# Per-tile epilogue (CIN output, three top layers) moved from VectorE to ScalarE, with the final accumulation split and interleaved with the top layers on TensorE

A Trainium2 kernel in raw Bass, reviewed for correctness before it was run.

## The reference

~~~python
import numpy as np
import jax
import jax.numpy as jnp
def _softmax(x, axis=-1):
    return jax.nn.softmax(x, axis=axis)
def _gelu(x):
    return jax.nn.gelu(x, approximate=True)
def _silu(x):
    return jax.nn.silu(x)
def _sigmoid(x):
    return jax.nn.sigmoid(x)
def _layernorm(x, axis=-1, eps=1e-05):
    m = jnp.mean(x, axis=axis, keepdims=True)
    v = jnp.var(x, axis=axis, keepdims=True)
    return (x - m) / jnp.sqrt(v + eps)
def _scatter_add(tgt, idx, src, axis=0):
    return tgt.at[idx].add(src)
def _segment_sum(src, seg, n):
    return jax.ops.segment_sum(src, seg, n)
kernel_name = 'mk_dlrm_tower_d1_rec_r8_67a9bd'
def setup_inputs(seed: int=0):
    np.random.seed(seed)
    _w = jnp.asarray
    def _rec_inputs():
        import jax
        import jax.numpy as jnp
        _tk = jax.random.key(seed)
        dense_ctx = jax.random.normal(jax.random.fold_in(_tk, 190), (512, 16), jnp.float32)
        ids = jnp.stack([jax.random.randint(jax.random.fold_in(_tk, 200 + f), (512,), 0, v, jnp.int32) for f, v in enumerate([1250, 1000, 12500, 12500, 125000, 1000, 125000, 12500, 125000, 1000, 1250, 12500, 12500, 1000, 1000, 125000, 125000, 1250, 125000, 1000, 12500, 1250, 12500, 12500, 1250, 1000])], axis=1)
        tbl_0 = 0.05 * jax.random.normal(jax.random.fold_in(_tk, 500 + 0), (1250, 32), jnp.float32)
        tbl_1 = 0.05 * jax.random.normal(jax.random.fold_in(_tk, 500 + 1), (1000, 32), jnp.float32)
        tbl_2 = 0.05 * jax.random.normal(jax.random.fold_in(_tk, 500 + 2), (12500, 32), jnp.float32)
        tbl_3 = 0.05 * jax.random.normal(jax.random.fold_in(_tk, 500 + 3), (12500, 32), jnp.float32)
        tbl_4 = 0.05 * jax.random.normal(jax.random.fold_in(_tk, 500 + 4), (125000, 32), jnp.float32)
        tbl_5 = 0.05 * jax.random.normal(jax.random.fold_in(_tk, 500 + 5), (1000, 32), jnp.float32)
        tbl_6 = 0.05 * jax.random.normal(jax.random.fold_in(_tk, 500 + 6), (125000, 32), jnp.float32)
        tbl_7 = 0.05 * jax.random.normal(jax.random.fold_in(_tk, 500 + 7), (12500, 32), jnp.float32)
        tbl_8 = 0.05 * jax.random.normal(jax.random.fold_in(_tk, 500 + 8), (125000, 32), jnp.float32)
        tbl_9 = 0.05 * jax.random.normal(jax.random.fold_in(_tk, 500 + 9), (1000, 32), jnp.float32)
        tbl_10 = 0.05 * jax.random.normal(jax.random.fold_in(_tk, 500 + 10), (1250, 32), jnp.float32)
        tbl_11 = 0.05 * jax.random.normal(jax.random.fold_in(_tk, 500 + 11), (12500, 32), jnp.float32)
        tbl_12 = 0.05 * jax.random.normal(jax.random.fold_in(_tk, 500 + 12), (12500, 32), jnp.float32)
        tbl_13 = 0.05 * jax.random.normal(jax.random.fold_in(_tk, 500 + 13), (1000, 32), jnp.float32)
        tbl_14 = 0.05 * jax.random.normal(jax.random.fold_in(_tk, 500 + 14), (1000, 32), jnp.float32)
        tbl_15 = 0.05 * jax.random.normal(jax.random.fold_in(_tk, 500 + 15), (125000, 32), jnp.float32)
        tbl_16 = 0.05 * jax.random.normal(jax.random.fold_in(_tk, 500 + 16), (125000, 32), jnp.float32)
        tbl_17 = 0.05 * jax.random.normal(jax.random.fold_in(_tk, 500 + 17), (1250, 32), jnp.float32)
        tbl_18 = 0.05 * jax.random.normal(jax.random.fold_in(_tk, 500 + 18), (125000, 32), jnp.float32)
        tbl_19 = 0.05 * jax.random.normal(jax.random.fold_in(_tk, 500 + 19), (1000, 32), jnp.float32)
        tbl_20 = 0.05 * jax.random.normal(jax.random.fold_in(_tk, 500 + 20), (12500, 32), jnp.float32)
        tbl_21 = 0.05 * jax.random.normal(jax.random.fold_in(_tk, 500 + 21), (1250, 32), jnp.float32)
        tbl_22 = 0.05 * jax.random.normal(jax.random.fold_in(_tk, 500 + 22), (12500, 32), jnp.float32)
        tbl_23 = 0.05 * jax.random.normal(jax.random.fold_in(_tk, 500 + 23), (12500, 32), jnp.float32)
        tbl_24 = 0.05 * jax.random.normal(jax.random.fold_in(_tk, 500 + 24), (1250, 32), jnp.float32)
        tbl_25 = 0.05 * jax.random.normal(jax.random.fold_in(_tk, 500 + 25), (1000, 32), jnp.float32)
        _rk = jax.random.fold_in(_tk, 7)
        W_top1 = 0.0606339 * jax.random.normal(jax.random.fold_in(_tk, 801), (272, 512), jnp.float32)
        W_top2 = 0.0441942 * jax.random.normal(jax.random.fold_in(_tk, 802), (512, 256), jnp.float32)
        W_top3 = 0.0625 * jax.random.normal(jax.random.fold_in(_tk, 803), (256, 1), jnp.float32)
        b_top1 = jnp.zeros((512,), jnp.float32)
        b_top2 = jnp.zeros((256,), jnp.float32)
        return (dense_ctx, ids, tbl_0, tbl_1, tbl_2, tbl_3, tbl_4, tbl_5, tbl_6, tbl_7, tbl_8, tbl_9, tbl_10, tbl_11, tbl_12, tbl_13, tbl_14, tbl_15, tbl_16, tbl_17, tbl_18, tbl_19, tbl_20, tbl_21, tbl_22, tbl_23, tbl_24, tbl_25, W_top1, b_top1, W_top2, b_top2, W_top3)
    dense_ctx, ids, tbl_0, tbl_1, tbl_2, tbl_3, tbl_4, tbl_5, tbl_6, tbl_7, tbl_8, tbl_9, tbl_10, tbl_11, tbl_12, tbl_13, tbl_14, tbl_15, tbl_16, tbl_17, tbl_18, tbl_19, tbl_20, tbl_21, tbl_22, tbl_23, tbl_24, tbl_25, W_top1, b_top1, W_top2, b_top2, W_top3 = _rec_inputs()
    def _L0_rec_setup():
        import jax, jax.numpy as jnp
        import numpy as np
        M_FIELDS = 26
        H1 = 128
        H2 = 128
        BATCH = 256
        EMB_K = 32
        def _cin_layer(x_prev, x0, W, b):
            return jnp.einsum('bik,bjk,hij->bhk', x_prev, x0, W) + b[None, :, None]
        key = jax.random.key(seed)
        k0, k1, k2, k3, k4 = jax.random.split(key, 5)
        inputs = jax.random.normal(k0, (BATCH, M_FIELDS, EMB_K), dtype=jnp.float32)
        W1 = jax.random.normal(k1, (H1, M_FIELDS, M_FIELDS), dtype=jnp.float32) * 0.05
        b1 = jax.random.normal(k2, (H1,), dtype=jnp.float32) * 0.05
        W2 = jax.random.normal(k3, (H2, H1, M_FIELDS), dtype=jnp.float32) * 0.05
        b2 = jax.random.normal(k4, (H2,), dtype=jnp.float32) * 0.05
        return {'inputs': inputs, 'W1': W1, 'b1': b1, 'W2': W2, 'b2': b2}
    _L0_rec_all = _L0_rec_setup()
    _L0_rec_in = {k: v for k, v in _L0_rec_all.items() if k in ('W1', 'b1', 'W2', 'b2')}
    del _L0_rec_all
    return {'dense_ctx': dense_ctx, 'ids': ids, 'tbl_0': tbl_0, 'tbl_1': tbl_1, 'tbl_2': tbl_2, 'tbl_3': tbl_3, 'tbl_4': tbl_4, 'tbl_5': tbl_5, 'tbl_6': tbl_6, 'tbl_7': tbl_7, 'tbl_8': tbl_8, 'tbl_9': tbl_9, 'tbl_10': tbl_10, 'tbl_11': tbl_11, 'tbl_12': tbl_12, 'tbl_13': tbl_13, 'tbl_14': tbl_14, 'tbl_15': tbl_15, 'tbl_16': tbl_16, 'tbl_17': tbl_17, 'tbl_18': tbl_18, 'tbl_19': tbl_19, 'tbl_20': tbl_20, 'tbl_21': tbl_21, 'tbl_22': tbl_22, 'tbl_23': tbl_23, 'tbl_24': tbl_24, 'tbl_25': tbl_25, 'W_top1': W_top1, 'b_top1': b_top1, 'W_top2': W_top2, 'b_top2': b_top2, 'W_top3': W_top3, 'L0_rec_W1': _L0_rec_in['W1'], 'L0_rec_b1': _L0_rec_in['b1'], 'L0_rec_W2': _L0_rec_in['W2'], 'L0_rec_b2': _L0_rec_in['b2']}
def reference(dense_ctx, ids, tbl_0, tbl_1, tbl_2, tbl_3, tbl_4, tbl_5, tbl_6, tbl_7, tbl_8, tbl_9, tbl_10, tbl_11, tbl_12, tbl_13, tbl_14, tbl_15, tbl_16, tbl_17, tbl_18, tbl_19, tbl_20, tbl_21, tbl_22, tbl_23, tbl_24, tbl_25, W_top1, b_top1, W_top2, b_top2, W_top3, L0_rec_W1, L0_rec_b1, L0_rec_W2, L0_rec_b2):
    import jax
    import jax.numpy as jnp
    def _L0_rec_ref(inputs, W1, b1, W2, b2):
        import jax, jax.numpy as jnp
        import numpy as np
        M_FIELDS = 26
        H1 = 128
        H2 = 128
        BATCH = 256
        EMB_K = 32
        def _cin_layer(x_prev, x0, W, b):
            return jnp.einsum('bik,bjk,hij->bhk', x_prev, x0, W) + b[None, :, None]
        x1 = _cin_layer(inputs, inputs, W1, b1)
        x2 = _cin_layer(x1, inputs, W2, b2)
        res = jnp.concatenate([x1, x2], axis=1)
        return jnp.sum(res, axis=-1)
    e = jnp.stack([tbl_0[ids[:, 0]], tbl_1[ids[:, 1]], tbl_2[ids[:, 2]], tbl_3[ids[:, 3]], tbl_4[ids[:, 4]], tbl_5[ids[:, 5]], tbl_6[ids[:, 6]], tbl_7[ids[:, 7]], tbl_8[ids[:, 8]], tbl_9[ids[:, 9]], tbl_10[ids[:, 10]], tbl_11[ids[:, 11]], tbl_12[ids[:, 12]], tbl_13[ids[:, 13]], tbl_14[ids[:, 14]], tbl_15[ids[:, 15]], tbl_16[ids[:, 16]], tbl_17[ids[:, 17]], tbl_18[ids[:, 18]], tbl_19[ids[:, 19]], tbl_20[ids[:, 20]], tbl_21[ids[:, 21]], tbl_22[ids[:, 22]], tbl_23[ids[:, 23]], tbl_24[ids[:, 24]], tbl_25[ids[:, 25]]], axis=1)
    z = _L0_rec_ref(e, L0_rec_W1, L0_rec_b1, L0_rec_W2, L0_rec_b2)
    z = z.reshape(z.shape[0], -1)
    h = jnp.concatenate([z, dense_ctx], axis=1)
    h = jnp.maximum(h @ W_top1 + b_top1, 0.0)
    h = jnp.maximum(h @ W_top2 + b_top2, 0.0)
    y = h @ W_top3
    return y
_drawn_inputs = setup_inputs
def setup_inputs(seed=0):
    import zlib
    import numpy as np
    out = dict(_drawn_inputs(seed))
    spreads = {'b_top1': (0.0, 2.0), 'b_top2': (0.0, 0.8)}
    factors = {'tbl_0': 8.0,
     'tbl_1': 8.0,
     'tbl_2': 8.0,
     'tbl_3': 8.0,
     'tbl_4': 8.0,
     'tbl_5': 8.0,
     'tbl_6': 8.0,
     'tbl_7': 8.0,
     'tbl_8': 8.0,
     'tbl_9': 8.0,
     'tbl_10': 8.0,
     'tbl_11': 8.0,
     'tbl_12': 8.0,
     'tbl_13': 8.0,
     'tbl_14': 8.0,
     'tbl_15': 8.0,
     'tbl_16': 8.0,
     'tbl_17': 8.0,
     'tbl_18': 8.0,
     'tbl_19': 8.0,
     'tbl_20': 8.0,
     'tbl_21': 7.843,
     'tbl_22': 8.0,
     'tbl_23': 8.0,
     'tbl_24': 8.0,
     'tbl_25': 8.0,
     'L0_rec_W1': 7.989,
     'L0_rec_W2': 4.2,
     'dense_ctx': 5.94}
    for name, (base, spread) in spreads.items():
        noise = np.random.default_rng([zlib.crc32(name.encode()), seed]).standard_normal(out[name].shape)
        drawn = base * np.exp(spread * noise) if base else spread * noise
        out[name] = jnp.asarray(drawn.astype(out[name].dtype))
    for name, factor in factors.items():
        out[name] = (out[name] * factor).astype(out[name].dtype)
    return out
~~~

## The kernel before

This version passed the check below.

~~~python
import concourse.bass as bass
from concourse import mybir
from contextlib import ExitStack
def dlrm_cin_tower(nc, x, out):
    fp32 = mybir.dt.float32
    i32 = mybir.dt.int32
    ALU = mybir.AluOpType
    ACT = mybir.ActivationFunctionType
    P = 128
    B, F = x["ids"].shape
    K = x["tbl_0"].shape[1]
    H = x["L0_rec_W1"].shape[0]
    DC = x["dense_ctx"].shape[1]
    O1 = x["W_top2"].shape[0]
    O2 = x["W_top3"].shape[0]
    T = B // P
    Q = P // K
    NG = P // Q
    HF = F // 2
    OFF = HF * (HF - 1) // 2
    NP = HF + OFF
    ONE = NP
    EF = NP + 1
    MA = EF + F
    PB = MA
    NS = MA + NP
    DB = NP + 1
    DX = DB + NP
    ND = DX + HF * HF
    GP = 4
    NB = NG // GP
    RING = 4
    JG = -(-F // 4)
    W_AT_ONCE = 4
    C1, C2 = O1 // P, O2 // P
    PARTS = [0, HF, F - 6, F - 2, F]
    NPART = len(PARTS) - 1
    def off(y):
        return HF + y * (y - 1) // 2
    ctx = ExitStack()
    with ctx:
        def sb(name, shape, dt=fp32):
            return ctx.enter_context(nc.sbuf_tensor(name, shape, dt))
        def sem(name):
            return ctx.enter_context(nc.semaphore(name))
        idx = sb("idx", [P, T, F], i32)
        E = sb("E", [P, T, F, K])
        late = sb("late", [P, NS * NG + 2 * JG * P + 2 * (2 + C1 + C2) * P])
        taken = [0]
        def part(n):
            taken[0] += n * P
            return late[:, taken[0] - n * P:taken[0]].rearrange("p (n b) -> p n b", b=P)
        D = late[:, 0:F * ND].rearrange("p (j n) -> p j n", n=ND)
        PT1 = late[:, 0:NS * NG].rearrange("p (s g) -> p s g", g=NG)
        taken[0] = NS * NG
        PT = [sb("PT0", [P, NS, NG]), PT1]
        BD = [sb(f"BD{i}", [P, NG, Q * F]) for i in range(2)]
        CA = [sb(f"CA{i}", [P, F, P]) for i in range(2)]
        CB = [sb(f"CB{i}", [P, F, P]) for i in range(2)]
        G4 = [part(JG) for i in range(2)]
        w1 = sb("w1", [H, F, F])
        w2 = CA[1][:, :, :].rearrange("p a b -> p (a b)").rearrange("p (m j) -> p m j", j=F)
        w2T = CB[1]
        S = sb("S", [H, ND])
        VA = sb("VA", [NP + 1, F, H])
        VB = sb("VB", [NP, F, H])
        W1G = sb("W1G", [4 * F, JG, H])
        ident = sb("ident", [P, P])
        wt1 = sb("wt1", [P, 2, O1])
        wt1d = sb("wt1d", [DC, O1])
        wt2 = sb("wt2", [P, C1, O2])
        wt3 = sb("wt3", [P, C2])
        bt1 = sb("bt1", [P, C1])
        bt2 = sb("bt2", [P, C2])
        b12 = sb("b12", [P, 2])
        b12k = sb("b12k", [P, 2])
        dn = sb("dn", [P, T, DC])
        dT = sb("dT", [DC, T, P])
        z = [part(2) for i in range(2)]
        h1 = [part(C1) for i in range(2)]
        h2 = [part(C2) for i in range(2)]
        y = sb("y", [1, T, P])
        bank = [ctx.enter_context(nc.psum_tensor(f"bank{i}", [P, 512], fp32)) for i in range(8)]
        ids_in, w1_in, w2_in, b12_in, b1_in = sem("ids_in"), sem("w1_in"), sem("w2_in"), sem("b12_in"), sem("b1_in")
        top_in, dn_in = sem("top_in"), sem("dn_in")
        gathered = [[sem(f"gathered{t}_{p}") for p in range(len(PARTS) - 1)] for t in range(T)]
        ident_zero, ident_ok = sem("ident_zero"), sem("ident_ok")
        s_ready = sem("s_ready")
        bd_zero = sem("bd_zero")
        prep_ps = sem("prep_ps")
        prep_sb = sem("prep_sb")
        sym_ok = sem("sym_ok")
        chain = sem("chain")
        e_ok = sem("e_ok")
        bd_ok = sem("bd_ok")
        pair_ok = sem("pair_ok")
        c_ps = sem("c_ps")
        c_sb = sem("c_sb")
        g_in = [sem(f"g_in{i}") for i in range(2)]
        f_done = sem("f_done")
        z_ok = sem("z_ok")
        l1_ps, l1_ok = sem("l1_ps"), sem("l1_ok")
        l2_ps, l2_ok = sem("l2_ps"), sem("l2_ok")
        l3_ps, y_ok, y_out = sem("l3_ps"), sem("y_ok"), sem("y_out")
        prep = ([("w2T", j) for j in range(0, F, W_AT_ONCE)] + [("d", 0)] + [("D", j) for j in range(F)]
                + [("w1", s) for s in range(0, JG, W_AT_ONCE)])
        prep_late = [("VA", j) for j in range(0, F, W_AT_ONCE)] + [("VB", j) for j in range(0, F, W_AT_ONCE)]
        N_W2T = -(-F // W_AT_ONCE)
        UNITS = 2 * NB
        def prep_bank(n):
            return bank[4 + n % RING]
        def g_rows(s):
            return min(4, F - 4 * s)
        block = ctx.enter_context(nc.Block())
        @block.sync
        def _(sp):
            sp.dma_start(idx[:, :, :], x["ids"].rearrange("(t p) f -> p t f", p=P)).then_inc(ids_in, 16)
            sp.dma_start(w2[:, :, :], x["L0_rec_W2"][:, :, :]).then_inc(w2_in, 16)
            sp.dma_start(w1[:, :, :], x["L0_rec_W1"][:, :, :]).then_inc(w1_in, 16)
            b1c = x["L0_rec_b1"].rearrange("(h o) -> h o", o=1)
            b2c = x["L0_rec_b2"].rearrange("(h o) -> h o", o=1)
            sp.dma_start(S[:, NP:NP + 1], b1c).then_inc(b1_in, 16)
            sp.dma_start(b12[:, 0:1], b1c).then_inc(b12_in, 16)
            sp.dma_start(b12[:, 1:2], b2c).then_inc(b12_in, 16)
            sp.dma_start(dn[:, :, :], x["dense_ctx"].rearrange("(t p) c -> p t c", p=P)).then_inc(dn_in, 16)
            sp.dma_start(wt1[:, :, :], x["W_top1"][0:2 * P, :].rearrange("(c p) o -> p c o", p=P)).then_inc(top_in, 16)
            sp.dma_start(wt1d[:, :], x["W_top1"][2 * P:, :]).then_inc(top_in, 16)
            sp.dma_start(wt2[:, :, :], x["W_top2"].rearrange("(p c) o -> p c o", c=C1)).then_inc(top_in, 16)
            sp.dma_start(wt3[:, :], x["W_top3"].rearrange("(p c) o -> p (c o)", c=C2)).then_inc(top_in, 16)
            sp.dma_start(bt1[:, :], x["b_top1"].rearrange("(p c) -> p c", c=C1)).then_inc(top_in, 16)
            sp.dma_start(bt2[:, :], x["b_top2"].rearrange("(p c) -> p c", c=C2)).then_inc(top_in, 16)
            for t in range(T):
                sp.wait_ge(c_sb, UNITS * t + NB)
                if t == 0:
                    sp.wait_ge(prep_ps, len(prep) + len(prep_late))
                if t >= 2:
                    sp.wait_ge(f_done, t - 1)
                for q in range(4):
                    n = len(range(q, F, 4))
                    sp.dma_start(G4[t % 2][q * F:(q + 1) * F, 0:n, :],
                                 CA[t % 2][EF:EF + F, q::4, :]).then_inc(g_in[t % 2], 16)
            sp.wait_ge(y_ok, T)
            sp.dma_start(out.rearrange("b o -> o b"), y[:, :, :].rearrange("o t p -> o (t p)")).then_inc(y_out, 16)
            sp.wait_ge(y_out, 16)
        @block.gpsimd
        def _(pool):
            nc.gpsimd.memset(ident[:, :], 0.0).then_inc(ident_zero, 1)
            pool.wait_ge(ident_zero, 1)
            nc.gpsimd.affine_select(out=ident[:, :], in_=ident[:, :], compare_op=ALU.not_equal, fill=1.0, base=0,
                                    pattern=[[-1, P]], channel_multiplier=1).then_inc(ident_ok, 1)
            pool.wait_ge(ids_in, 16)
            for t in range(T):
                for p, (lo, hi) in enumerate(zip(PARTS, PARTS[1:])):
                    for f in range(lo, hi):
                        pool.indirect_dma_start(
                            out=E[:, t, f, :], out_offset=None, in_=x[f"tbl_{f}"][:, :],
                            in_offset=bass.IndirectOffsetOnAxis(ap=idx[:, t, f:f + 1], axis=0),
                        ).then_inc(gathered[t][p], 16)
        @block.vector
        def _(dve):
            links = [0]
            def link(ins):
                links[0] += 1
                ins.then_inc(chain, 1)
                dve.wait_ge(chain, links[0])
            for i in range(2):
                last = nc.vector.memset(BD[i][:, :, :], 0.0)
            last.then_inc(bd_zero, 1)
            dve.wait_ge(w1_in, 16)
            wf = w1[:, :, :].rearrange("p i j -> p (i j)")
            for half, base in ((0, 0), (HF, DB)):
                d0 = half * (F + 1)
                nc.vector.tensor_copy(S[:, base:base + HF], wf[:, d0:d0 + (HF - 1) * (F + 1) + 1:F + 1])
                for n in range(1, HF):
                    nc.vector.tensor_tensor(S[:, base + off(n):base + off(n) + n], w1[:, half:half + n, half + n],
                                            w1[:, half + n, half:half + n], ALU.add)
            nc.vector.tensor_tensor(S[:, DX:].rearrange("p (a b) -> p a b", b=HF), w1[:, 0:HF, HF:],
                                    w1[:, HF:, 0:HF].rearrange("p b a -> p a b"), ALU.add).then_inc(s_ready, 1)
            dve.wait_ge(b12_in, 32)
            nc.vector.tensor_scalar(b12k[:, :], b12[:, :], float(K), None, ALU.mult)
            def pairs(t):
                buf = PT[t % 2]
                if t == 1:
                    dve.wait_ge(prep_ps, len(prep) + len(prep_late))
                if t >= 2:
                    dve.wait_ge(c_ps, UNITS * (t - 1))
                if t < 2:
                    nc.vector.memset(buf[:, ONE, :], 1.0)
                for p, (lo, hi) in enumerate(zip(PARTS, PARTS[1:])):
                    dve.wait_ge(gathered[t][p], 16 * (hi - lo))
                    nc.vector.transpose(buf[:, EF + lo:EF + hi, :].rearrange("p f g -> p (f g)"),
                                        E[:, t, lo:hi, :].rearrange("p f k -> p (f k)")).then_inc(e_ok, 1)
                    dve.wait_ge(e_ok, t * NPART + p + 1)
                    first, base = (EF, 0) if hi <= HF else (EF + HF, PB)
                    a, b = (lo, hi) if hi <= HF else (lo - HF, hi - HF)
                    e = buf[:, first:first + HF, :]
                    last = nc.vector.tensor_tensor(buf[:, base + a:base + b, :], e[:, a:b, :], e[:, a:b, :], ALU.mult)
                    for n in range(max(a, 1), b):
                        last = nc.vector.tensor_tensor(buf[:, base + off(n):base + off(n) + n, :], e[:, 0:n, :],
                                                       e[:, n:n + 1, :].to_broadcast([P, n, NG]), ALU.mult)
                    last.then_inc(pair_ok, 1)
            def symmetrize():
                dve.wait_ge(prep_sb, len(prep))
                X = D[:, :, DX:].rearrange("p j (a b) -> p j a b", b=HF)
                Df = D[:, :, :].rearrange("p j n -> p (j n)")
                for n in range(HF):
                    link(nc.vector.tensor_tensor(D[:, HF:, n], D[:, HF:, n], X[:, n, n, :], ALU.add))
                    link(nc.vector.tensor_tensor(D[:, 0:HF, DB + n], D[:, 0:HF, DB + n], X[:, HF + n, :, n], ALU.add))
                for n in range(1, HF):
                    a = D[:, HF:, off(n):off(n) + n]
                    b = D[:, 0:HF, DB + off(n):DB + off(n) + n]
                    link(nc.vector.tensor_tensor(a, a, X[:, 0:n, n, :].rearrange("p x b -> p b x"), ALU.add))
                    link(nc.vector.tensor_tensor(b, b, X[:, HF:HF + n, :, n].rearrange("p x a -> p a x"), ALU.add))
                    link(nc.vector.tensor_tensor(a, a, X[:, n, 0:n, :].rearrange("p x b -> p b x"), ALU.add))
                    link(nc.vector.tensor_tensor(b, b, X[:, HF + n, :, 0:n], ALU.add))
                nc.vector.tensor_copy(y[:, 0, 0:1], D[0:1, 0, 0:1]).then_inc(sym_ok, 1)
            def z_out(t):
                dve.wait_ge(f_done, t + 1)
                if t >= 2:
                    dve.wait_ge(l1_ps, t - 1)
                zb = bank[4 + t % 2]
                nc.vector.tensor_scalar(z[t % 2][:, 0, :], zb[:, P:2 * P], b12k[:, 0:1], None, ALU.add)
                nc.vector.tensor_scalar(z[t % 2][:, 1, :], zb[:, 0:P], b12k[:, 1:2], None, ALU.add).then_inc(z_ok, 1)
            def relu(dst, src, bias, n):
                for c in range(n):
                    last = nc.vector.tensor_scalar(dst[:, c, :], src[:, c * P:(c + 1) * P], bias[:, c:c + 1], 0.0,
                                                   ALU.add, ALU.max)
                return last
            def l1_out(t):
                dve.wait_ge(l1_ps, t + 1)
                if t >= 2:
                    dve.wait_ge(l2_ps, t - 1)
                relu(h1[t % 2], bank[6], bt1, C1).then_inc(l1_ok, 1)
            def l2_out(t):
                dve.wait_ge(l2_ps, t + 1)
                if t >= 2:
                    dve.wait_ge(l3_ps, t - 1)
                relu(h2[t % 2], bank[7], bt2, C2).then_inc(l2_ok, 1)
            def l3_out(t):
                dve.wait_ge(l3_ps, t + 1)
                nc.vector.tensor_copy(y[:, t, :], bank[7][0:1, 2 * P:3 * P]).then_inc(y_ok, 1)
            dve.wait_ge(top_in, 16 * 6)
            pairs(0)
            symmetrize()
            z_out(0)
            for t in range(1, T):
                pairs(t)
                l1_out(t - 1)
                z_out(t)
                l2_out(t - 1)
                l3_out(t - 1)
            l1_out(T - 1)
            l2_out(T - 1)
            l3_out(T - 1)
        @block.scalar
        def _(act):
            def empty(plan, first):
                for n, (kind, j) in enumerate(plan, first):
                    act.wait_ge(prep_ps, n + 1)
                    src = prep_bank(n)
                    if kind == "d":
                        dst, src = dT[:, :, :], src[0:DC, 0:T * P].rearrange("c (t p) -> c t p", p=P)
                    elif kind == "D":
                        dst, src = D[:, j, :], src[:, 0:ND]
                    else:
                        full = {"w2T": w2T, "w1": W1G, "VA": VA, "VB": VB}[kind]
                        m = min(W_AT_ONCE, full.shape[1] - j)
                        dst = full[:, j:j + m, :]
                        src = src[0:full.shape[0], 0:m * P].rearrange("p (j h) -> p j h", h=H)
                    nc.scalar.copy(dst, src).then_inc(prep_sb, 1)
            def block_diagonal(t):
                act.wait_ge(e_ok, NPART * (t + 1))
                if t == 0:
                    act.wait_ge(bd_zero, 1)
                if t >= 2:
                    act.wait_ge(c_ps, UNITS * (t - 1))
                for q in range(Q):
                    rows = slice(q * K, (q + 1) * K)
                    last = nc.scalar.copy(BD[t % 2][rows, :, q * F:(q + 1) * F],
                                          PT[t % 2][rows, EF:EF + F, :].rearrange("p f g -> p g f"))
                last.then_inc(bd_ok, 1)
            def moments(t):
                if t >= 2:
                    act.wait_ge(f_done, t - 1)
                    act.wait_ge(g_in[t % 2], 64 * (t // 2))
                for n in range(UNITS):
                    u = UNITS * t + n
                    act.wait_ge(c_ps, u + 1)
                    C, rows = ((CA, MA), (CB, NP))[n // NB]
                    g0 = (n % NB) * GP
                    dst = C[t % 2][0:rows, :, :].rearrange("s j (q g) -> s g q j", q=Q)[:, g0:g0 + GP, :, :]
                    src = bank[u % RING][0:rows, 0:GP * Q * F].rearrange("s (g q j) -> s g q j", g=GP, q=Q)
                    nc.scalar.copy(dst, src).then_inc(c_sb, 1)
            empty(prep, 0)
            for t in range(T):
                block_diagonal(t)
                moments(t)
                if t == 0:
                    empty(prep_late, len(prep))
        @block.tensor
        def _(pe):
            def fill(plan, first):
                for n, (kind, j) in enumerate(plan, first):
                    if n >= RING:
                        pe.wait_ge(prep_sb, n - RING + 1)
                    ps = prep_bank(n)
                    if kind == "w2T":
                        for i in range(j, min(j + W_AT_ONCE, F)):
                            last = nc.tensor.transpose(ps[:, (i - j) * P:(i - j + 1) * P], w2[:, :, i], ident[:, :])
                    elif kind == "d":
                        pe.wait_ge(dn_in, 16)
                        for t in range(T):
                            last = nc.tensor.transpose(ps[0:DC, t * P:(t + 1) * P], dn[:, t, :], ident[:, :])
                    elif kind == "D":
                        if j == 0:
                            pe.wait_ge(prep_sb, N_W2T)
                            pe.wait_ge(s_ready, 1)
                            pe.wait_ge(b1_in, 16)
                        last = nc.tensor.matmul(ps[:, 0:ND], w2T[:, j, :], S[:, :], start=True, stop=True)
                    elif kind == "w1":
                        for s in range(j, min(j + W_AT_ONCE, JG)):
                            k = g_rows(s) * F
                            src = w1[:, :, :].rearrange("h i j -> h (i j)")[:, 4 * s * F:4 * s * F + k]
                            last = nc.tensor.transpose(ps[0:k, (s - j) * P:(s - j + 1) * P], src, ident[:, :])
                    else:
                        lo, m = {"VA": (0, NP + 1), "VB": (DB, NP)}[kind]
                        for i in range(j, min(j + W_AT_ONCE, F)):
                            last = nc.tensor.transpose(ps[0:m, (i - j) * P:(i - j + 1) * P], D[:, i, lo:lo + m],
                                                       ident[:, :])
                    last.then_inc(prep_ps, 1)
            def moments(t):
                pe.wait_ge(pair_ok, NPART * t + 1)
                pe.wait_ge(bd_ok, t + 1)
                for n in range(UNITS):
                    u = UNITS * t + n
                    if n == NB:
                        pe.wait_ge(pair_ok, NPART * (t + 1))
                    if u >= RING:
                        pe.wait_ge(c_sb, u - RING + 1)
                    lo, m = ((0, MA), (PB, NP))[n // NB]
                    for i in range(GP):
                        g = (n % NB) * GP + i
                        last = nc.tensor.matmul(bank[u % RING][0:m, i * Q * F:(i + 1) * Q * F],
                                                PT[t % 2][:, lo:lo + m, g], BD[t % 2][:, g, :], start=True, stop=True)
                    last.then_inc(c_ps, 1)
            def final(t):
                pe.wait_ge(c_sb, UNITS * t + NB)
                if t == 0:
                    pe.wait_ge(prep_sb, len(prep) + len(prep_late))
                if t >= 2:
                    pe.wait_ge(z_ok, t - 1)
                zb = bank[4 + t % 2]
                for j in range(F):
                    nc.tensor.matmul(zb[:, 0:P], VA[:, j, :], CA[t % 2][0:NP + 1, j, :], start=(j == 0), stop=False)
                pe.wait_ge(c_sb, UNITS * (t + 1))
                for j in range(F):
                    nc.tensor.matmul(zb[:, 0:P], VB[:, j, :], CB[t % 2][0:NP, j, :], start=False, stop=(j == F - 1))
                pe.wait_ge(g_in[t % 2], 64 * (t // 2 + 1))
                for s in range(JG):
                    k = g_rows(s) * F
                    last = nc.tensor.matmul(zb[:, P:2 * P], W1G[0:k, s, :], G4[t % 2][0:k, s, :],
                                            start=(s == 0), stop=(s == JG - 1))
                last.then_inc(f_done, 1)
            def layer1(t):
                pe.wait_ge(z_ok, t + 1)
                if t == 0:
                    pe.wait_ge(top_in, 16 * 6)
                if t >= 1:
                    pe.wait_ge(l1_ok, t)
                for c in range(C1):
                    dst = bank[6][:, c * P:(c + 1) * P]
                    for i in range(2):
                        nc.tensor.matmul(dst, wt1[:, i, c::C1], z[t % 2][:, i, :], start=(i == 0), stop=False)
                    last = nc.tensor.matmul(dst, wt1d[:, c::C1], dT[:, t, :], start=False, stop=True)
                last.then_inc(l1_ps, 1)
            def layer2(t):
                pe.wait_ge(l1_ok, t + 1)
                if t >= 1:
                    pe.wait_ge(l2_ok, t)
                for c in range(C2):
                    for i in range(C1):
                        last = nc.tensor.matmul(bank[7][:, c * P:(c + 1) * P], wt2[:, i, c::C2], h1[t % 2][:, i, :],
                                                start=(i == 0), stop=(i == C1 - 1))
                last.then_inc(l2_ps, 1)
            def layer3(t):
                pe.wait_ge(l2_ok, t + 1)
                if t >= 1:
                    pe.wait_ge(y_ok, t)
                for i in range(C2):
                    last = nc.tensor.matmul(bank[7][0:1, 2 * P:3 * P], wt3[:, i:i + 1], h2[t % 2][:, i, :],
                                            start=(i == 0), stop=(i == C2 - 1))
                last.then_inc(l3_ps, 1)
            pe.wait_ge(ident_ok, 1)
            pe.wait_ge(w2_in, 16)
            pe.wait_ge(w1_in, 16)
            fill(prep, 0)
            moments(0)
            pe.wait_ge(sym_ok, 1)
            fill(prep_late, len(prep))
            final(0)
            for t in range(1, T):
                moments(t)
                layer1(t - 1)
                final(t)
                layer2(t - 1)
                layer3(t - 1)
            layer1(T - 1)
            layer2(T - 1)
            layer3(T - 1)
def kernel(**inputs):
    import numpy as _np
    import concourse.bacc as _bacc
    from concourse import mybir as _mybir
    from concourse.bass_utils import run_bass_kernel_spmd as _run
    nc = _bacc.Bacc("TRN2", target_bir_lowering=False, num_devices=1)
    arrays, args = {}, {}
    for name in inputs:
        a = _np.ascontiguousarray(inputs[name])
        arrays[f"in_{name}_dram"] = a
        args[name] = nc.dram_tensor(f"in_{name}_dram", a.shape, _mybir.dt.from_np(a.dtype), kind="ExternalInput").ap()
    rows = inputs["ids"].shape[0]
    out = nc.dram_tensor("out_0_dram", (rows, 1), _mybir.dt.float32, kind="ExternalOutput").ap()
    dlrm_cin_tower(nc, args, out)
    r = _run(nc, [arrays], core_ids=[0])
    return r.results[0]["out_0_dram"]
~~~

## The change

VectorE should do only the transposes and pair products, so that it can prepare later tiles without waiting for the epilogue of earlier ones. ScalarE takes over the evacuation of the CIN sums and of the three top layers, using `activation` with a per-partition bias and Identity or Relu, except for the third layer, which is a `copy`. On TensorE the CIN accumulation is cut into `final_a`, `final_b` and `final_g`. The small layers of the previous tile are slotted between these parts, so that TensorE has work while ScalarE evacuates.

~~~diff
--- before.py
+++ after.py
@@ -84,8 +84,9 @@
         ids_in, w1_in, w2_in, b12_in, b1_in = sem("ids_in"), sem("w1_in"), sem("w2_in"), sem("b12_in"), sem("b1_in")
         top_in, dn_in = sem("top_in"), sem("dn_in")
         gathered = [[sem(f"gathered{t}_{p}") for p in range(len(PARTS) - 1)] for t in range(T)]
         ident_zero, ident_ok = sem("ident_zero"), sem("ident_ok")
+        b12k_ok = sem("b12k_ok")
         s_ready = sem("s_ready")
         bd_zero = sem("bd_zero")
         prep_ps = sem("prep_ps")
         prep_sb = sem("prep_sb")
@@ -176,9 +177,9 @@
                                             w1[:, half + n, half:half + n], ALU.add)
             nc.vector.tensor_tensor(S[:, DX:].rearrange("p (a b) -> p a b", b=HF), w1[:, 0:HF, HF:],
                                     w1[:, HF:, 0:HF].rearrange("p b a -> p a b"), ALU.add).then_inc(s_ready, 1)
             dve.wait_ge(b12_in, 32)
-            nc.vector.tensor_scalar(b12k[:, :], b12[:, :], float(K), None, ALU.mult)
+            nc.vector.tensor_scalar(b12k[:, :], b12[:, :], float(K), None, ALU.mult).then_inc(b12k_ok, 1)
             def pairs(t):
                 buf = PT[t % 2]
                 if t == 1:
                     dve.wait_ge(prep_ps, len(prep) + len(prep_late))
@@ -213,46 +214,12 @@
                     link(nc.vector.tensor_tensor(b, b, X[:, HF:HF + n, :, n].rearrange("p x a -> p a x"), ALU.add))
                     link(nc.vector.tensor_tensor(a, a, X[:, n, 0:n, :].rearrange("p x b -> p b x"), ALU.add))
                     link(nc.vector.tensor_tensor(b, b, X[:, HF + n, :, 0:n], ALU.add))
                 nc.vector.tensor_copy(y[:, 0, 0:1], D[0:1, 0, 0:1]).then_inc(sym_ok, 1)
-            def z_out(t):
-                dve.wait_ge(f_done, t + 1)
-                if t >= 2:
-                    dve.wait_ge(l1_ps, t - 1)
-                zb = bank[4 + t % 2]
-                nc.vector.tensor_scalar(z[t % 2][:, 0, :], zb[:, P:2 * P], b12k[:, 0:1], None, ALU.add)
-                nc.vector.tensor_scalar(z[t % 2][:, 1, :], zb[:, 0:P], b12k[:, 1:2], None, ALU.add).then_inc(z_ok, 1)
-            def relu(dst, src, bias, n):
-                for c in range(n):
-                    last = nc.vector.tensor_scalar(dst[:, c, :], src[:, c * P:(c + 1) * P], bias[:, c:c + 1], 0.0,
-                                                   ALU.add, ALU.max)
-                return last
-            def l1_out(t):
-                dve.wait_ge(l1_ps, t + 1)
-                if t >= 2:
-                    dve.wait_ge(l2_ps, t - 1)
-                relu(h1[t % 2], bank[6], bt1, C1).then_inc(l1_ok, 1)
-            def l2_out(t):
-                dve.wait_ge(l2_ps, t + 1)
-                if t >= 2:
-                    dve.wait_ge(l3_ps, t - 1)
-                relu(h2[t % 2], bank[7], bt2, C2).then_inc(l2_ok, 1)
-            def l3_out(t):
-                dve.wait_ge(l3_ps, t + 1)
-                nc.vector.tensor_copy(y[:, t, :], bank[7][0:1, 2 * P:3 * P]).then_inc(y_ok, 1)
-            dve.wait_ge(top_in, 16 * 6)
             pairs(0)
             symmetrize()
-            z_out(0)
             for t in range(1, T):
                 pairs(t)
-                l1_out(t - 1)
-                z_out(t)
-                l2_out(t - 1)
-                l3_out(t - 1)
-            l1_out(T - 1)
-            l2_out(T - 1)
-            l3_out(T - 1)
         @block.scalar
         def _(act):
             def empty(plan, first):
                 for n, (kind, j) in enumerate(plan, first):
@@ -290,14 +257,52 @@
                     g0 = (n % NB) * GP
                     dst = C[t % 2][0:rows, :, :].rearrange("s j (q g) -> s g q j", q=Q)[:, g0:g0 + GP, :, :]
                     src = bank[u % RING][0:rows, 0:GP * Q * F].rearrange("s (g q j) -> s g q j", g=GP, q=Q)
                     nc.scalar.copy(dst, src).then_inc(c_sb, 1)
+            def z_out(t):
+                act.wait_ge(f_done, t + 1)
+                if t == 0:
+                    act.wait_ge(b12k_ok, 1)
+                if t >= 2:
+                    act.wait_ge(l1_ps, t - 1)
+                zb = bank[4 + t % 2]
+                nc.scalar.activation(z[t % 2][:, 0, :], zb[:, P:2 * P], ACT.Identity, bias=b12k[:, 0:1])
+                nc.scalar.activation(z[t % 2][:, 1, :], zb[:, 0:P], ACT.Identity, bias=b12k[:, 1:2]).then_inc(z_ok, 1)
+            def relu(dst, src, bias, n):
+                for c in range(n):
+                    last = nc.scalar.activation(dst[:, c, :], src[:, c * P:(c + 1) * P], ACT.Relu,
+                                                bias=bias[:, c:c + 1])
+                return last
+            def l1_out(t):
+                act.wait_ge(l1_ps, t + 1)
+                if t == 0:
+                    act.wait_ge(top_in, 16 * 6)
+                if t >= 2:
+                    act.wait_ge(l2_ps, t - 1)
+                relu(h1[t % 2], bank[6], bt1, C1).then_inc(l1_ok, 1)
+            def l2_out(t):
+                act.wait_ge(l2_ps, t + 1)
+                if t >= 2:
+                    act.wait_ge(l3_ps, t - 1)
+                relu(h2[t % 2], bank[7], bt2, C2).then_inc(l2_ok, 1)
+            def l3_out(t):
+                act.wait_ge(l3_ps, t + 1)
+                nc.scalar.copy(y[:, t, :], bank[7][0:1, 2 * P:3 * P]).then_inc(y_ok, 1)
             empty(prep, 0)
-            for t in range(T):
+            block_diagonal(0)
+            moments(0)
+            empty(prep_late, len(prep))
+            for t in range(1, T):
                 block_diagonal(t)
+                z_out(t - 1)
                 moments(t)
-                if t == 0:
-                    empty(prep_late, len(prep))
+                l1_out(t - 1)
+                l2_out(t - 1)
+                l3_out(t - 1)
+            z_out(T - 1)
+            l1_out(T - 1)
+            l2_out(T - 1)
+            l3_out(T - 1)
         @block.tensor
         def _(pe):
             def fill(plan, first):
                 for n, (kind, j) in enumerate(plan, first):
@@ -342,24 +347,27 @@
                         g = (n % NB) * GP + i
                         last = nc.tensor.matmul(bank[u % RING][0:m, i * Q * F:(i + 1) * Q * F],
                                                 PT[t % 2][:, lo:lo + m, g], BD[t % 2][:, g, :], start=True, stop=True)
                     last.then_inc(c_ps, 1)
-            def final(t):
+            def final_a(t):
                 pe.wait_ge(c_sb, UNITS * t + NB)
                 if t == 0:
                     pe.wait_ge(prep_sb, len(prep) + len(prep_late))
                 if t >= 2:
                     pe.wait_ge(z_ok, t - 1)
-                zb = bank[4 + t % 2]
                 for j in range(F):
-                    nc.tensor.matmul(zb[:, 0:P], VA[:, j, :], CA[t % 2][0:NP + 1, j, :], start=(j == 0), stop=False)
+                    nc.tensor.matmul(bank[4 + t % 2][:, 0:P], VA[:, j, :], CA[t % 2][0:NP + 1, j, :],
+                                     start=(j == 0), stop=False)
+            def final_b(t):
                 pe.wait_ge(c_sb, UNITS * (t + 1))
                 for j in range(F):
-                    nc.tensor.matmul(zb[:, 0:P], VB[:, j, :], CB[t % 2][0:NP, j, :], start=False, stop=(j == F - 1))
+                    nc.tensor.matmul(bank[4 + t % 2][:, 0:P], VB[:, j, :], CB[t % 2][0:NP, j, :],
+                                     start=False, stop=(j == F - 1))
+            def final_g(t):
                 pe.wait_ge(g_in[t % 2], 64 * (t // 2 + 1))
                 for s in range(JG):
                     k = g_rows(s) * F
-                    last = nc.tensor.matmul(zb[:, P:2 * P], W1G[0:k, s, :], G4[t % 2][0:k, s, :],
+                    last = nc.tensor.matmul(bank[4 + t % 2][:, P:2 * P], W1G[0:k, s, :], G4[t % 2][0:k, s, :],
                                             start=(s == 0), stop=(s == JG - 1))
                 last.then_inc(f_done, 1)
             def layer1(t):
                 pe.wait_ge(z_ok, t + 1)
@@ -396,15 +404,19 @@
             fill(prep, 0)
             moments(0)
             pe.wait_ge(sym_ok, 1)
             fill(prep_late, len(prep))
-            final(0)
+            final_a(0)
+            final_b(0)
+            final_g(0)
             for t in range(1, T):
                 moments(t)
                 layer1(t - 1)
-                final(t)
+                final_a(t)
                 layer2(t - 1)
+                final_b(t)
                 layer3(t - 1)
+                final_g(t)
             layer1(T - 1)
             layer2(T - 1)
             layer3(T - 1)
 def kernel(**inputs):
~~~

## The check

The check is the build for the chip, then a run in the instruction-level simulator with its race detector on. The run must end, and the outputs must be finite and agree with the reference within bounds. The ways it can end:

A. it passes
B. a data race: two accesses to the same memory (SBUF, PSUM or DRAM) that nothing orders, a PSUM bank conflict among them
C. a semaphore race: a wait that different increments can meet, or an increment or clear that is not ordered with a wait and can change what the wait sees
D. deadlock or hang: instructions wait on each other for ever, whether the build finds the cycle, the simulator stops, or the run times out
E. NaN or inf turns up in an output or on the way
F. wrong values: finite, but they differ from the reference by more than the check allows
G. a read of memory that was never written or still holds another tile's data, or an access out of bounds
H. the build refuses the kernel: no space, an operand or instruction that the hardware rules do not allow, or a check of the builder such as low-precision accumulation
I. the chip stops the program with an error

## The review, before the run

Sizes used below: T=4, F=26, NP=91, MA=118, NS=209, ND=352, NB=8, UNITS=16, NPART=4, JG=7, C1=4, C2=2.

**Deadlock, the first risk of a new engine order.**
- ScalarE now runs `block_diagonal(t)`, `z_out(t-1)`, `moments(t)`, then `l1_out`, `l2_out` and `l3_out` of t-1.
- TensorE runs `moments(t)`, `layer1(t-1)`, `final_a(t)`, `layer2(t-1)`, `final_b(t)`, `layer3(t-1)`, `final_g(t)`.
- Trip t=1:
  - `z_out(0)` needs `f_done` 1. TensorE gives that before `moments(1)`, from `c_sb` 16, the full `prep_sb` and `g_in[0]` 64, and all three precede `z_out(0)`.
  - `layer1(0)` needs `z_ok` 1, given before ScalarE's `moments(1)`.
  - `final_a(1)` needs `c_sb` 24 and `final_b(1)` needs 32. Both are reached before `l1_out(0)` blocks.
  - `layer2(0)` then meets `l1_out(0)`, and `layer3(0)` meets `l2_out(0)`.
  - `final_g(1)` needs only the SP copies, which wait on `c_sb` 24.
- Trip t=2: `moments(2)` waits on `f_done` 1 and `g_in[0]` 64, both already past. `final_g(2)` needs `g_in[0]` 128, from SP after `c_sb` 40.
- Tail: `z_out(3)` needs `f_done` 4, which follows `layer3(2)`. That in turn needs `l2_ok` 3 and `y_ok` 2. No cycle found.

**Bank 7 deserves the least trust.**
- `layer2(t)` writes it, and nothing in `layer2` waits on `y_ok` for the read in `l3_out(t-1)`.
- The cover is indirect. `pe.wait_ge(l1_ok, t + 1)` is met by `l1_out(t)`, which ScalarE issues after `l3_out(t-1)` in every trip and in the tail.
- The old VectorE order gave the same cover. In-order completion on ScalarE was already relied on in `block_diagonal`, where only the last copy increments.
- `layer3(t)` waits `l2_ok` t+1, so it cannot meet `l2_out(t)`.

**Other PSUM banks.**
- Banks 4 and 5: `final_a(t)` waits `z_ok` t-1 for t>=2, which covers `z_out(t-2)`. Meanwhile TensorE uses only the other bank or banks 0-3, 6 and 7.
- Bank 6: `layer1(t)` waits `l1_ok` t.
- Splitting the sum is safe. The matmuls issued in between go to bank 7, and a starting matmul clears only its own bank's written-bits (the Trainium skill, "PSUM — Partial Sum Buffer").
- `final_g`'s start comes after `final_b` ends, as before. It clears bits in columns 0:P but leaves the data.

**VectorE running ahead.**
- `pairs(1)` overwrites `D` through PT1 (columns 0 to 6688 of `late`). It waits for the full `prep_ps`, so TensorE has finished reading `D`.
- `pairs(2)` and `pairs(3)` wait `c_ps` 16 and 32. Those follow `bd_ok`, so ScalarE's reads of PT are covered too.
- `e_ok` and `pair_ok` have one producer and >= waits, so extra counts do no harm.

**SBUF reuse in `late`.**
- `z` (8480-8992) and `h1[0]` (8992-9504) overlap `D`, which ends at 9152. Their writers wait on `f_done` or `l1_ps`, after the last `D` transpose.
- `z`, `h1` and `h2` double buffers are guarded by `l1_ps`, `l2_ps` and `l3_ps` >= t-1.
- `CA` and `CB` reuse still waits on `f_done`, incremented in `final_g` after both earlier parts.

**New cross-engine operands.**
- `b12k` is written by VectorE, and ScalarE waits `b12k_ok` 1.
- `bt1` and `bt2` are covered by `act.wait_ge(top_in, 16 * 6)`, which needs all six loads.
- VectorE's early write of `y[:, 0, 0:1]` is ordered before ScalarE's by `sym_ok`, then TensorE, then `l3_ps`. SP waits `y_ok` 4.

**Build and numerics.**
- Shapes match: [128,128] fp32 from PSUM, [128,1] fp32 bias and [1,128] for `y`.
- Identity with a bias operand and Relu compute the same add and max as before. The outputs land in SBUF.
- `ACT` was already defined. One semaphore is added, about 48 in all.
- No uninitialised read: both column ranges of the z bank are fully written for 128 partitions.

Chances: A 93%, B 3%, C 1%, D 1%, E 0.3%, F 0.7%, G 0.3%, H 0.5%, I 0.2%.

Forecast: A

## The result

The version passed the check.

## Which parts matter

Each of these was run through the same check:

- the change without its part at lines 180 to 254 (from `nc.vector.tensor_scalar(b12k[:, :], b12[:, :], float(K), None, ALU.mul`) of the kernel before: deadlocked ("DeadlockException: Deadlock detected! / simulate(): machine quiescent with 61 timeline(s) still parked — deadlock: /   core 0 I-1472: parked on DeviceAcquire { device: Engine { engine: PE, component: WAIT_STAGE }, role: OTHER, parts: DeviceParts { mask: 65535, mode: 0 } }")
- the change without its part at lines 294 to 299 (from `empty(prep, 0)`) of the kernel before: deadlocked ("DeadlockException: Deadlock detected! / simulate(): machine quiescent with 17 timeline(s) still parked — deadlock: /   core 0 I-1414: parked on SemWait { wait: SyncWait { sync_type: semaphore, id: 140, ant_name: Some("z_ok"), wait_mode: sem_ge_imm, wait_value: Some(1), wait_reg: None }, receive_overhead_ns: 12 }")

## Why

**The engine order closes without a cycle.** In trip t, ScalarE's code order is `block_diagonal(t)`, `z_out(t - 1)`, `moments(t)`, `l1_out(t - 1)`, `l2_out(t - 1)`, `l3_out(t - 1)`. TensorE's is `moments(t)`, `layer1(t - 1)`, `final_a(t)`, `layer2(t - 1)`, `final_b(t)`, `layer3(t - 1)`, `final_g(t)`. `z_out(t - 1)` waits on `f_done` t, which `final_g(t - 1)` gives earlier in TensorE's code, in the trip before or before the loop. In trip t, `final_a` and `final_b` wait for `c_sb`, which ScalarE's `moments(t)` gives before `l1_out(t - 1)` waits; for t >= 2 `final_a` also waits for `z_ok` t-1, which `z_out(t - 2)` gives one trip earlier.

Two runs with a part left out show how tight this handshake is.

- **Without lines 180 to 254**, VectorE keeps the old epilogue and never increments `b12k_ok`. In code order ScalarE reaches `z_out(0)` before its `moments(1)`, and `act.wait_ge(b12k_ok, 1)` is never met. `c_sb` stays at 16. TensorE's `moments(1)` comes before `layer1(0)`, and its unit u=20 waits for `c_sb` 17. VectorE, in its old `l1_out(0)`, waits for the `l1_ps` that `layer1(0)` would give. The reported deadlock agrees; its one printed line shows a PE wait stage and names no semaphore, so this chain is read from the code.
- **Without lines 294 to 299**, nobody runs the epilogue. TensorE finishes `moments(1)` and stops in `layer1(0)` at `pe.wait_ge(z_ok, t + 1)`. The message names `z_ok` with wait value 1.

So the removal on VectorE and the new calls on ScalarE must come together.

A nearby slip would be `l1_out(t - 1)` before `moments(t)` on ScalarE. At t=1 it would wait for `l1_ps` 1 from `layer1(0)`, which stands after TensorE's `moments(1)`; that needs `c_sb` 17 from the ScalarE `moments(1)` behind the wait. Not run.

**Bank 7.** `layer2(t)` has no wait on `y_ok` for the read in `l3_out(t-1)`. It waits `pe.wait_ge(l1_ok, t + 1)`, and ScalarE issues `l1_out(t)` after `l3_out(t-1)`, in the next trip or in the tail. Issuing `l1_out(t)` ahead of that read would remove the cover and let a TensorE write meet a ScalarE read in one bank. Not run.

**The split accumulation.** In the loop, between `final_a(t)` and `final_b(t)`, TensorE runs only `layer2(t - 1)`, in bank 7. Its `start` cannot clear written-bits in bank 4 or 5, since clearing is confined to the bank being written (the Trainium skill, "PSUM — Partial Sum Buffer"). `final_g` starts a second group in the same bank only after `final_b` has closed the first, as before the change. Starting it between the two would make `final_b` overwrite `final_a`'s sums. Not run.

**VectorE running ahead.** It no longer stops at the epilogue, so its own waits must protect the buffers. `pairs(1)` writes `PT1`, which shares bytes with `D`, after `dve.wait_ge(prep_ps, len(prep) + len(prep_late))`. `pairs(2)` and `pairs(3)` wait for `c_ps` 16 and 32. Those counts follow `bd_ok`, so ScalarE's reads of `PT` are over too.

**Operands that crossed engines.** `b12k` is now written by VectorE and read by ScalarE, ordered by `b12k_ok`. `bt1` and `bt2` are ordered by `act.wait_ge(top_in, 16 * 6)`. Both were same-engine or VectorE-side orders before.

The evidence does not settle whether each wait is needed on its own: the first run drops the `b12k_ok` increment together with the whole VectorE removal. The TensorE split was not tried separately, and no timing is shown.

## On a chip

Several handoffs put one increment on the last of a row of ScalarE instructions, and bank 7 leans on ScalarE issue order. The skill page on PSUM calls the ScalarE queue strict FIFO and says that a collision raises an error while the run completes; no chip run of this kernel is shown. Whether the move saves time is also open, since no timing is shown.

## The review in hindsight

The forecast was right. The step that decided it was walking the new ScalarE and TensorE orders side by side at t=1, with the point that `c_sb` 24 and 32, which `final_a(1)` and `final_b(1)` wait for, "are reached before `l1_out(0)` blocks". The second run left out the ScalarE calls and stopped at `z_ok` 1, the wait the review had placed in `layer1(0)`.

It also found the least direct order, bank 7 covered through `l1_ok` rather than `y_ok`, and closed it by the position of `l3_out(t-1)`.

One small gap: under "SBUF reuse in `late`" it checks `z` and `h1` against `D` but leaves out `G4`, at 6688 to 8480, which also lies inside `D`. The unchanged `sp.wait_ge(prep_ps, len(prep) + len(prep_late))` covers it, so the outcome is not touched.

## What to carry to other kernels

When work moves from one engine to another, write the new order of the engine that gains the work side by side with that of every engine it exchanges semaphores with (here TensorE, VectorE and SP) and, for each wait, find the increment and everything that stands before it in its own engine's code. Move the calls, the increments and the removals together: each run above that left one side out deadlocked. Then look for orders that used to lie within one engine's own code and waits, such as a bias now written on one engine and read on another, and for buffers that a freed engine can now reach earlier.
